# A change to a kernel

A Trainium2 kernel in raw Bass. Each change is traced through the code before it is run; then its result is given, and at the end why.

## The inputs

From the reference program:

~~~python
kernel_name = 'mk_audio_tower_d1_tok_audfeat512_r4_bc9121'
~~~

The reference program's inputs, by name, type and shape:

~~~text
x: float32 [64, 375, 8]
L0_tok_W: float32 [128, 128]
L0_tok_b: float32 [128]
L0_attn_gamma: float32 [128]
L0_attn_beta: float32 [128]
L0_attn_w_qkv: float32 [128, 384]
L0_attn_res_kernel: float32 [8, 1, 33, 1]
L0_attn_w_out: float32 [128, 128]
L0_attn_b_out: float32 [128]
L0_ffn_gate_w: float32 [128, 8]
L0_ffn_gate_b: float32 [8]
L0_ffn_w1: float32 [8, 128, 256]
L0_ffn_b1: float32 [8, 256]
L0_ffn_w2: float32 [8, 256, 128]
L0_ffn_b2: float32 [8, 128]
~~~

## The kernel

This version passes the check below. Parts that the changes do not touch are left out, as marked.

~~~python
import concourse.bass as bass
from concourse import mybir
from contextlib import ExitStack
F32 = mybir.dt.float32
U32 = mybir.dt.uint32
ALU = mybir.AluOpType
ACT = mybir.ActivationFunctionType
AX = mybir.AxisListType
RMAX = bass.bass_isa.ReduceOp.max
B, L, C = 64, 375, 8
PATCH, STRIDE = 16, 8
D = PATCH * C
NP = (L - PATCH) // STRIDE + 1
HEADS, DH = 8, 16
M = D // 2
PAD = -NP % M
KER = 33
ITERS = 6
EXPERTS, HID = 8, 256
EPS = 1e-5
NS = NP + 1
HALF = 64
BB = 8
UN = BB // 2
BLOCKS = B // BB
TT = 120
TILES = BB * NP // TT
BT = TILES * TT
BTP = BT + 8
GR = 4
SL = 2 * UN
NY = NS + DH
BW = SL * NS
PADW = float(PAD) ** 0.5
LAM = 3.0625
MU = LAM / 3.5
# ... lines 37 to 43 stand in the diff
        return
    eng.wait_ge(sem, value)
def wait_apart(eng, met, *waits):
    waits = [(s, v if isinstance(v, int) else eng.to_reg(v)) for s, v in waits]
    eng.wait_ge(*met)
    for s, v in waits:
        wait(eng, s, v)
class Steps:
    def __init__(self, eng, sem, per, met):
        self.eng, self.sem, self.per, self.met, self.base, self.k = eng, sem, per, met, 0, 0
    def start(self, block):
        self.base, self.k = block * self.per, 0
    def done(self, ins, apart=False):
        ins.then_inc(self.sem, 1)
        self.k += 1
        if apart:
            wait_apart(self.eng, self.met, (self.sem, self.base + self.k))
        else:
            self.eng.wait_ge(self.sem, self.base + self.k)
# ... lines 63 to 74 left out
def tower(nc, x, tok_w, tok_b, gamma, beta, w_qkv, res_k, w_out, b_out, gate_w, gate_b, w1, b1, w2, b2,
          consts, scratch, out):
    ctx = ExitStack()
    with ctx:
        def sb(name, shape, dt=F32):
            return ctx.enter_context(nc.sbuf_tensor(name, shape, dt))
        def sem(name):
            return ctx.enter_context(nc.semaphore(name))
        bank = [ctx.enter_context(nc.psum_tensor(f"bank{i}", [128, 512], F32)) for i in range(8)]
        cn = sb("cn", [128, CN_W])
        ident = cn[:, 0:128]
# ... lines 86 to 91 left out
        wout_sb = sb("wout_sb", [D, D])
# ... lines 93 to 95 left out
        bands = sb("bands", [128, HEADS, NS])
        gw_sb = sb("gw_sb", [D, EXPERTS])
        gb_sb = sb("gb_sb", [128, EXPERTS])
        w1_sb = sb("w1_sb", [D, EXPERTS, HID])
# ... lines 100 to 103 left out
        resid = sb("resid", [TT, BLOCKS * TILES, D])
        vals = sb("vals", [128, BLOCKS * UN, D])
        gram = sb("gram", [128, BLOCKS * GR * SL, NY])
# ... lines 107 to 122 left out
        E = [sb(f"E{i}", [128, SL, NS]) for i in range(2)]
        X = [sb(f"X{i}", [128, SL, HALF]) for i in range(2)]
        XT = [sb(f"XT{i}", [128, SL, NY]) for i in range(2)]
        mx = [sb(f"mx{i}", [128, SL]) for i in range(2)]
        r0 = sb("r0", [128, SL])
        cs0 = sb("cs0", [128, SL])
        rs = [sb(f"rs{i}", [128, SL]) for i in range(2)]
        ri = [sb(f"ri{i}", [128, SL]) for i in range(2)]
        rx = [sb(f"rx{i}", [128, SL]) for i in range(2)]
        cmax = sb("cmax", [128, 1])
        den = sb("den", [128, 2])
        den2 = sb("den2", [128, 2])
# ... lines 135 to 151 stand in the diff
        topf = sb("topf", [TT, TILES, 8])
        oh1 = sb("oh1", [TT, TILES, EXPERTS])
        oh2 = sb("oh2", [TT, TILES, EXPERTS])
        dl = sb("dl", [TT, TILES, EXPERTS])
        ex = sb("ex", [TT, TILES, EXPERTS])
# ... lines 157 to 163 stand in the diff
        outb = sb("outb", [TT, TILES, D])
        s_cn, s_wa, s_wb, s_wc = sem("s_cn"), sem("s_wa"), sem("s_wb"), sem("s_wc")
        s_kraw, s_kpad, s_scr, s_band, s_bands = sem("s_kraw"), sem("s_kpad"), sem("s_scr"), sem("s_band"), sem("s_bands")
        s_init, s_psum = sem("s_init"), sem("s_psum")
        s_pat, s_pt, s_patT, s_h, s_h0 = sem("s_pat"), sem("s_pt"), sem("s_patT"), sem("s_h"), sem("s_h0")
        s_mv, s_sd, s_x1, s_res = sem("s_mv"), sem("s_sd"), sem("s_x1"), sem("s_res")
        s_nm, s_nt, s_normT = sem("s_nm"), sem("s_nt"), sem("s_normT")
        s_q, s_k, s_v, s_qk, s_vals, s_vx = sem("s_q"), sem("s_k"), sem("s_v"), sem("s_qk"), sem("s_vals"), sem("s_vx")
        s_s, s_sub, s_ex, s_norm, s_x = sem("s_s"), sem("s_sub"), sem("s_ex"), sem("s_norm"), sem("s_x")
        s_c0, s_mx = sem("s_c0"), sem("s_mx")
        s_xt, s_xte, s_g, s_gram, s_cs = sem("s_xt"), sem("s_xte"), sem("s_g"), sem("s_gram"), sem("s_cs")
# ... lines 175 to 190 stand in the diff
                                                            sem("s_wtt"), sem("s_wT"), sem("s_b2"), sem("s_acc"))
# ... lines 192 to 198 stand in the diff
        def over_blocks(eng, body):
            body(0)
# ... lines 201 to 206 stand in the diff
        def _(sp):
            def load_patches(blk):
                wait(sp, s_pt, blk)
                for t, p, b, n, c in pieces:
                    src = bass.AP(tensor=x.tensor, offset=(blk * BB + b) * (L * C) + n * STRIDE * C,
                                  ap=[[STRIDE * C, c], [1, D]])
                    sp.dma_start(pat[p:p + c, t, :], src).then_inc(s_pat, 16)
# ... lines 214 to 218 left out
            for lo, _ in halves:
                src = bass.AP(tensor=scratch.tensor, offset=0, ap=[[1, NS], [2 * NP + 1, HEADS], [1, NS]])
                sp.dma_start(band[lo:lo + NS, :, :], src).then_inc(s_band, 16)
            load_patches(1)
            with sp.Fori(2, BLOCKS) as blk:
                load_patches(blk)
            out_rows = out.rearrange("b n d -> (b n) d")
            def store(blk):
                sp.wait_ge(s_mix, 8 * blk + 8)
                sp.dma_start(out_rows[bass.ds(blk * BT, BT), :].rearrange("(t p) d -> p t d", p=TT),
                             outb[:, :, :]).then_inc(s_out, 16)
            store(0)
            with sp.Fori(1, BLOCKS) as blk:
                store(blk)
            sp.wait_ge(s_out, 16 * BLOCKS)
        @block.gpsimd
# ... lines 235 to 241 stand in the diff
            pool.wait_ge(s_pat, 16 * len(pieces))
            pool.dma_start(gw_sb[:, :], gate_w).then_inc(s_wc, 16)
            pool.dma_start(gb_sb[:, :], gate_b.partition_broadcast(128)).then_inc(s_wc, 16)
            pool.dma_start(w1_sb[:, :, :], w1.rearrange("e h f -> h e f")).then_inc(s_wc, 16)
# ... lines 246 to 248 left out
            def residual(blk):
                pool.wait_ge(s_h0, blk + 1)
                pool.tensor_tensor(out=h0b[:, :, :], in0=h0[:, :, :],
                                   in1=bout_sb[0:TT, :].unsqueeze(1).broadcast_to([TT, TILES, D]),
                                   op=ALU.add).then_inc(s_hb, 1)
                pool.wait_ge(s_hb, blk + 1)
                pool.wait_ge(s_x1, blk + 1)
                pool.tensor_tensor(out=rows3(resid, blk, TILES), in0=h0b[:, :, :], in1=x1[:, :, :],
                                   op=ALU.add).then_inc(s_res, 1)
            def values(blk, g):
                i = blk * GR + g
                pool.wait_ge(s_vals, blk + 1)
                wait(pool, s_g, i - 1)
                src = vals[:, bass.ds(blk * UN, UN), 2 * DH * g:2 * DH * (g + 1)]
                pool.tensor_copy(XT[g % 2][:, :, NS:NY].rearrange("p (u a) d -> p u a d", a=2),
                                 src.rearrange("p u (a d) -> p u a d", a=2)).then_inc(s_vx, 1)
            def scale_rows(blk, g):
                i = blk * GR + g
                pool.wait_ge(s_norm, i + 1)
                wait(pool, s_xt, i - 1)
                pool.tensor_tensor(out=X[g % 2][:, :, 0:NS], in0=E[g % 2][:, :, :],
                                   in1=rx[g % 2][:, :].unsqueeze(2).broadcast_to([128, SL, NS]),
                                   op=ALU.mult).then_inc(s_x, 1)
                pool.tensor_tensor(out=rowsum[:, bass.ds(i * SL, SL)], in0=rs[g % 2][:, :],
                                   in1=ri[g % 2][:, :], op=ALU.mult).then_inc(s_d2, 1)
            pool.wait_ge(s_init, N_INIT)
            pool.wait_ge(s_wa, 16 * N_WA)
            residual(0)
            def body(blk, more=True):
                for g in range(GR):
                    scale_rows(blk, g)
                    values(blk, g)
                    if g == 2 and more:
                        residual(blk + 1)
            body(0)
            with pool.Fori(1, BLOCKS - 1) as blk:
                body(blk)
# ... lines 286 to 308 stand in the diff
            act.dma_start(tokw_sb[:, :], tok_w).then_inc(s_wa, 16)
            act.dma_start(tokb_sb[:, :], tok_b.partition_broadcast(128)).then_inc(s_wa, 16)
            act.dma_start(gam_sb[:, :], gamma.unsqueeze(1)).then_inc(s_wa, 16)
            act.dma_start(bet_sb[:, :], beta.unsqueeze(1)).then_inc(s_wa, 16)
            act.dma_start(wqkv_sb[:, :], w_qkv).then_inc(s_wa, 16)
            act.dma_start(bout_sb[:, :], b_out.partition_broadcast(128)).then_inc(s_wa, 16)
            act.dma_start(wout_sb[:, :], w_out).then_inc(s_wb, 16)
            def patches(blk):
                act.wait_ge(s_pt, blk + 1)
                wait(act, s_h, blk)
                act.activation(patT[:, 0:BT], bank[0][:, 0:BT], ACT.Copy).then_inc(s_patT, 1)
            def roots(blk):
                act.wait_ge(s_mv, blk + 1)
                act.activation(sd[:, 0, :], mv[:, :, 1], ACT.Sqrt, bias=cn[0:TT, CN_EPS:CN_EPS + 1])
                act.activation(sd[:, 1, :], mv[:, :, 1], ACT.Sqrt, bias=cn[0:TT, CN_EPS2:CN_EPS2 + 1],
                               scale=1.0 + EPS).then_inc(s_sd, 1)
            def normed(blk):
                act.wait_ge(s_nt, blk + 1)
                wait(act, s_v, blk)
                act.activation(normT[:, :, 1:NS], bank[0][:, 0:BT].rearrange("p (b n) -> p b n", b=BB),
                               ACT.Identity, bias=bet_sb[:, 0:1], scale=gam_sb[:, 0:1]).then_inc(s_normT, 1)
            def queries_keys(blk):
                q = bank[2][:, 0:BW].rearrange("p (b n) -> p b n", b=BB)
                act.wait_ge(s_q, blk + 1)
                act.activation(qeo[:, :, 0, :], q, ACT.Copy, scale=cn[:, CN_ME:CN_ME + 1]).then_inc(s_qk, 1)
                act.activation(qeo[:, :, 1, :], q, ACT.Copy, scale=cn[:, CN_MO:CN_MO + 1]).then_inc(s_qk, 1)
                act.wait_ge(s_k, blk + 1)
                act.activation(kT[:, :, :], bank[3][:, 0:BW].rearrange("p (b n) -> p b n", b=BB),
                               ACT.Copy).then_inc(s_qk, 1)
            def values(blk):
                act.wait_ge(s_v, blk + 1)
                act.activation(rows3(vals, blk, UN), bank[0][:, :].rearrange("p (u d) -> p u d", u=UN),
                               ACT.Copy).then_inc(s_vals, 1)
# ... lines 342 to 345 left out
            def xt_out(i, b):
                act.wait_ge(s_xt, i + 1)
                wait(act, s_cs, i - 1)
                wait(act, s_g, i - 1)
                act.activation(XT[b][:, :, 0:NS], turned, ACT.Copy).then_inc(s_xte, 1)
            def gram_out(i):
                act.wait_ge(s_g, i + 1)
                act.activation(rows3(gram, i, SL), bank[7][:, 0:SL * NY].rearrange("p (s n) -> p s n", s=SL),
                               ACT.Copy).then_inc(s_gram, 1)
# ... lines 355 to 357 left out
            act.wait_ge(s_init, N_FIRST)
# ... lines 359 to 385 left out
            with act.Fori(1, BLOCKS - 2) as blk:
                body(blk)
            body(BLOCKS - 2, ahead=False)
            body(BLOCKS - 1, more=False, ahead=False)
            last = BLOCKS * GR - 1
            gram_out(last - 1)
            xt_out(last, last % 2)
            gram_out(last)
            act.wait_ge(s_init, N_INIT)
# ... lines 395 to 426 stand in the diff
                    act.wait_ge(s_up, j + 1)
# ... lines 428 to 458 stand in the diff
                dve.memset(bk[:, :], 0.0).then_inc(s_psum, 1)
            dve.memset(kpad[:, :], 0.0).then_inc(s_kpad, 1)
            dve.wait_ge(s_kraw, 16)
            dve.wait_ge(s_kpad, 1)
            first = NP - KER // 2
            dve.tensor_copy(kpad[:, first:first + KER], kraw[:, :]).then_inc(s_kpad, 1)
# ... lines 465 to 468 left out
            def ln_stats(src, st, m, chain):
# ... lines 470 to 480 left out
            def embed(blk):
                a1.start(blk)
                dve.wait_ge(s_h, blk + 1)
                wait(dve, s_res, blk)
                dve.tensor_tensor(out=h0[:, :, :],
                                  in0=bank[1][0:TT, 0:TILES * D].rearrange("p (t d) -> p t d", t=TILES),
                                  in1=tokb_sb[0:TT, :].unsqueeze(1).broadcast_to([TT, TILES, D]),
                                  op=ALU.add).then_inc(s_h0, 1)
                dve.wait_ge(s_h0, blk + 1)
                ln_stats(lambda t: h0[:, t, :], stats, mv, a1).then_inc(s_mv, 1)
            def norms(blk):
                dve.wait_ge(s_sd, blk + 1)
                a1.done(dve.reciprocal(rstd[:, :, :], sd[:, :, :]))
                wait(dve, s_nt, blk)
# ... lines 495 to 497 left out
            def subtract(i, b):
# ... lines 499 to 502 left out
                wait(dve, s_x, i - 1)
# ... lines 504 to 506 left out
            def normalise(i, b):
# ... lines 508 to 516 left out
                dve.tensor_scalar(e[:, :, 0], e[:, :, 0], PADW, None, ALU.mult).then_inc(s_norm, 1)
                a2.end()
            def columns(i, b):
                dve.wait_ge(s_xte, i + 1)
                dve.reduce_sum(cs0[:, :], XT[b][:, :, 0:NS], AX.X).then_inc(s_c0, 1)
                dve.wait_ge(s_c0, i + 1)
                dve.scalar_tensor_tensor(out=colsum[:, bass.ds(i * SL, SL)], in0=XT[b][:, :, 0],
                                         scalar=PADW - 1.0, in1=cs0[:, :], op0=ALU.mult,
                                         op1=ALU.add).then_inc(s_cs, 1)
# ... lines 526 to 554 left out
            dve.tensor_scalar(den[:, 0:1], cmax[:, :], cn[:, CN_COL:CN_COL + 1], None, ALU.mult).then_inc(s_den, 1)
            dve.wait_ge(s_den2, 1)
            dve.tensor_tensor(out=dprod[:, :], in0=den2[:, 0:1], in1=den2[:, 1:2], op=ALU.mult).then_inc(s_dmax, 1)
            dve.wait_ge(s_dmax, 2)
            dve.reciprocal(drec[:, :], dprod[:, :]).then_inc(s_dmax, 1)
            dve.wait_ge(s_dmax, 3)
            dve.tensor_scalar(lamc[:, :], drec[:, :], LAM, None, ALU.mult).then_inc(s_lamc, 1)
# ... lines 562 to 596 stand in the diff
                ln_apply(xn, lambda t: r[:, t, :], mv2, rstd2).then_inc(s_xn, 1)
# ... lines 598 to 608 stand in the diff
                c2.done(ins)
                dve.tensor_tensor(out=dl[:, :, :], in0=lg[:, :, :], in1=every(top[:, :, 0], EXPERTS),
                                  op=ALU.subtract).then_inc(s_dl, 1)
# ... lines 612 to 617 stand in the diff
                c2.done(dve.tensor_tensor(out=oh2[:, :, :], in0=places, in1=every(topf[:, :, 1], EXPERTS),
                                          op=ALU.is_equal))
                c2.done(dve.tensor_tensor(out=oh1[:, :, :], in0=oh1[:, :, :], in1=oh2[:, :, :], op=ALU.add))
                dve.wait_ge(s_exg, blk + 1)
                c2.done(dve.tensor_tensor(out=em[:, :, :], in0=ex[:, :, :], in1=oh1[:, :, :], op=ALU.mult))
                dve.reduce_sum(es[:, :], em[:, :, :], AX.X).then_inc(s_es, 1)
                dve.wait_ge(s_es, blk + 1)
# ... lines 625 to 671 stand in the diff
                if e == EXPERTS - 1:
                    dst = outb
# ... lines 674 to 705 stand in the diff
                return pe.matmul(out, lhsT, rhs, start=start, stop=stop, skip_group_check=True)
            met = (s_cn, 16)
            pe.wait_ge(s_psum, 8)
            pe.wait_ge(s_init, N_FIRST)
            pe.wait_ge(s_cn, 16)
            def patches(blk):
                pe.wait_ge(s_pat, 16 * len(pieces) * blk + 16 * len(pieces))
                wait(pe, s_vals, blk)
                for t in range(TILES):
                    ins = pe.transpose(bank[0][:, t * TT:(t + 1) * TT], pat[:, t, :], ident[0:TT, 0:TT])
                ins.then_inc(s_pt, 1)
            def embed(blk):
                pe.wait_ge(s_patT, blk + 1)
                wait(pe, s_h0, blk)
# ... lines 720 to 727 left out
            def qkv(blk):
                pe.wait_ge(s_normT, blk + 1)
                rhs = normT[:, :, 0:NS]
                mm(bank[2][:, 0:BW].rearrange("p (b n) -> p b n", b=BB), wqkv_sb[:, 0:D], rhs).then_inc(s_q, 1)
                mm(bank[3][:, 0:BW].rearrange("p (b n) -> p b n", b=BB), wqkv_sb[:, D:2 * D], rhs).then_inc(s_k, 1)
# ... lines 733 to 736 left out
            def scores(blk, g):
# ... lines 738 to 740 left out
                wait(pe, s_sub, i - 1)
# ... lines 742 to 747 left out
            def turn(i, b):
                pe.wait_ge(s_x, i + 1)
                wait(pe, s_xte, i)
# ... lines 751 to 754 left out
            def pair(out_bank, c, t, s, rhs, **flags):
                n = rhs.shape[-1]
                for lo, hi in halves:
                    ins = mm(out_bank[lo:hi, c:c + n], t[lo:hi, s, 0:NS], rhs[lo:hi, :], **flags)
                return ins
# ... lines 760 to 796 left out
            with pe.Fori(1, BLOCKS - 2) as blk:
                body(blk)
            body(BLOCKS - 2, ahead=False)
            body(BLOCKS - 1, more=False, ahead=False)
            last = BLOCKS * GR - 1
            turn(last, last % 2)
            products(last, last % 2)
            pe.wait_ge(s_wc, 16 * N_WC)
            pe.wait_ge(s_wb, 16)
            pe.transpose(bank[6][:, 0:2 * EXPERTS], b1_rows[:, :], ident[0:16, 0:16]).then_inc(s_b1t, 1)
# ... lines 807 to 937 stand in the diff
def shape_constants():
    import numpy as np
    cn = np.zeros((128, CN_W), np.float32)
    cn[:, 0:128] = np.eye(128)
    p = np.arange(128)
    cn[:, CN_ME] = np.where(p // DH % 2 == 0, DH ** -0.5, 0.0)
    cn[:, CN_MO] = np.where(p // DH % 2 == 1, DH ** -0.5, 0.0)
    cn[:, CN_ROW] = np.where(p % HALF == 0, PADW, 1.0)
    cn[:, CN_COL] = np.where(p % HALF == 0, 1.0 / PADW, np.where(p % HALF < NS, 1.0, 0.0))
    cn[:, CN_EPS] = EPS
    cn[:, CN_EPS2] = EPS ** 2
    cn[:, CN_IOTA:CN_IOTA + EXPERTS] = np.arange(EXPERTS)
    return cn
def kernel(**inputs):
# ... lines 952 to 962 left out
    scratch = nc.dram_tensor("scratch", (HEADS, 2 * NP + 1), F32, kind="Internal").ap()
# ... lines 964 to 967 left out
~~~

## The check

Each version is built for the chip and then run in the instruction-level simulator with its race detector on. The run must end, and the outputs must be finite and agree with the reference within bounds. A version can fail by a data race, a semaphore race, a deadlock, NaN or inf, wrong values, a read of memory that it has not written, or a refusal by the build. The simulator fills memory that was never written with NaN and refuses most reads of bytes that still belong to an earlier tile.

## Change 1, to the kernel above

~~~diff
--- before.py
+++ after.py
@@ -37,7 +37,11 @@
 S_SCALE = 1.0 / (3.5 * LAM)
 T_OUT = 0.6875 * LAM / MU
 T_IN = 0.84375 / T_OUT
-WARM_A, WARM_B = 1, 5
+WARM_A, WARM_B, WARM_C = 1, 5, 1
+CUT = (0, 11, 22, 32)
+NG = 3
+SLOTS = GR * SL
+POINTS = 13
 CN_ME, CN_MO, CN_ROW, CN_COL, CN_EPS, CN_EPS2, CN_IOTA, CN_W = 128, 129, 130, 131, 132, 133, 134, 144
 def wait(eng, sem, value):
     if isinstance(value, int) and value <= 0:
@@ -135,17 +139,15 @@
         dprod = sb("dprod", [128, 1])
         drec = sb("drec", [128, 1])
         lamc = sb("lamc", [128, 1])
-        P0 = [sb(f"P0{g}", [128, SL, NS]) for g in range(GR)]
-        P = [sb(f"P{g}", [128, SL, NS]) for g in range(GR)]
-        Y = [sb(f"Y{g}", [128, SL, DH]) for g in range(GR)]
-        W = [sb(f"W{g}", [128, SL, NS]) for g in range(GR)]
-        T = [sb(f"T{g}", [128, SL, NS]) for g in range(GR)]
-        vblk = sb("vblk", [128, UN, D])
+        def part(name):
+            whole = sb(name, [128, SLOTS, NS])
+            return [whole[:, CUT[g]:CUT[g + 1], :] for g in range(NG)]
+        P0, P, Q, W, T = part("P0"), part("P"), part("Q"), part("W"), part("T")
         O = sb("O", [128, UN, D])
         OT = sb("OT", [D, BTP])
         xn = nm
         stats2, mv2, sd2, rstd2 = stats, mv, sd[:, 0, :], rstd[:, 0, :]
-        xnT = sb("xnT", [D, BTP])
+        xnT = [sb(f"xnT{i}", [D, BTP]) for i in range(2)]
         lg = sb("lg", [TT, TILES, EXPERTS])
         top = sb("top", [TT, TILES, 8])
         topi = sb("topi", [TT, TILES, 8], U32)
@@ -157,7 +159,7 @@
         em = sb("em", [TT, TILES, EXPERTS])
         es = sb("es", [TT, TILES])
         er = sb("er", [TT, TILES])
-        wt = sb("wt", [TT, TILES, EXPERTS])
+        wt = [sb(f"wt{i}", [TT, TILES, EXPERTS]) for i in range(2)]
         wT = sb("wT", [EXPERTS, BTP])
         hT = [[sb(f"hT{i}{f}", [128, BTP]) for f in range(2)] for i in range(2)]
         acc = sb("acc", [TT, TILES, D])
@@ -175,16 +177,15 @@
         s_d1, s_d2, s_hb = sem("s_d1"), sem("s_d2"), sem("s_hb")
         s_den, s_den2, s_lamc, s_dd, s_dmax, s_es = (sem("s_den"), sem("s_den2"), sem("s_lamc"), sem("s_dd"),
                                                       sem("s_dmax"), sem("s_es"))
-        s_p0 = [sem(f"s_p0{g}") for g in range(GR)]
-        s_p = [sem(f"s_p{g}") for g in range(GR)]
-        s_pp = [sem(f"s_pp{g}") for g in range(GR)]
-        s_w = [sem(f"s_w{g}") for g in range(GR)]
-        s_t = [sem(f"s_t{g}") for g in range(GR)]
-        s_ww = [sem(f"s_ww{g}") for g in range(GR)]
-        s_y = [sem(f"s_y{g}") for g in range(GR)]
-        s_r = [sem(f"s_r{g}") for g in range(GR)]
-        s_o = [sem(f"s_o{g}") for g in range(GR)]
-        s_vb, s_ot, s_OT, s_pr, s_h1 = sem("s_vb"), sem("s_ot"), sem("s_OT"), sem("s_pr"), sem("s_h1")
+        s_p0 = [sem(f"s_p0{g}") for g in range(NG)]
+        s_p = [sem(f"s_p{g}") for g in range(NG)]
+        s_pp = [sem(f"s_pp{g}") for g in range(NG)]
+        s_w = [sem(f"s_w{g}") for g in range(NG)]
+        s_qs = [sem(f"s_qs{g}") for g in range(NG)]
+        s_t = [sem(f"s_t{g}") for g in range(NG)]
+        s_ww = [sem(f"s_ww{g}") for g in range(NG)]
+        s_r, s_o = sem("s_r"), sem("s_o")
+        s_ot, s_OT, s_pr, s_h1 = sem("s_ot"), sem("s_OT"), sem("s_pr"), sem("s_h1")
         s_b1t, s_b1 = sem("s_b1t"), sem("s_b1")
         s_mv2, s_sd2, s_xn, s_xnt, s_xnT = sem("s_mv2"), sem("s_sd2"), sem("s_xn"), sem("s_xnt"), sem("s_xnT")
         s_gt, s_dl, s_exg, s_wt, s_wtt, s_wT, s_b2, s_acc = (sem("s_gt"), sem("s_dl"), sem("s_exg"), sem("s_wt"),
@@ -192,7 +193,7 @@
         s_up, s_hT, s_dn, s_mix, s_d3, s_d4, s_out = (sem("s_up"), sem("s_hT"), sem("s_dn"), sem("s_mix"), sem("s_d3"),
                                                sem("s_d4"), sem("s_out"))
         N_WA, N_WC = 6, 6
-        N_FIRST, N_INIT = 4, 11
+        N_FIRST, N_INIT = 4, 12
         halves = [(0, NS), (HALF, HALF + NS)]
         pieces = patch_pieces()
         block = ctx.enter_context(nc.Block())
@@ -201,6 +202,13 @@
             with eng.Fori(1, BLOCKS - 1) as blk:
                 body(blk)
             body(BLOCKS - 1)
+        def ffn_of(blk):
+            return blk - 2 if 0 <= blk - 2 < BLOCKS else None
+        def chain_of(blk):
+            return blk - 1 if 0 <= blk - 1 < BLOCKS else None
+        UPS = {0: 0, 1: 1, 2: 2, 4: 3, 6: 4, 7: 5, 8: 6, 10: 7}
+        DOWNS = {2: 0, 3: 1, 5: 2, 6: 3, 8: 4, 9: 5, 11: 6, 12: 7}
+        MIXES = {3: 0, 4: 1, 6: 2, 7: 3, 9: 4, 10: 5, 11: 6, 12: 7}
         def rows3(ap, blk, n):
             return ap[:, bass.ds(blk * n, n), :]
         @block.sync
@@ -235,7 +243,7 @@
         def _(pool):
             for t in (normT[:, :, :], patT[:, BT:BTP], X[0][:, :, :], X[1][:, :, :]):
                 pool.memset(t, 0.0).then_inc(s_init, 1)
-            for t in (xnT[:, BT:BTP], OT[:, BT:BTP], wT[:, BT:BTP], hT[0][0][:, BT:BTP], hT[0][1][:, BT:BTP],
+            for t in (xnT[0][:, BT:BTP], xnT[1][:, BT:BTP], OT[:, BT:BTP], wT[:, BT:BTP], hT[0][0][:, BT:BTP], hT[0][1][:, BT:BTP],
                       hT[1][0][:, BT:BTP], hT[1][1][:, BT:BTP]):
                 pool.memset(t, 0.0).then_inc(s_init, 1)
             pool.wait_ge(s_wa, 16 * N_WA)
@@ -286,23 +294,24 @@
             body(BLOCKS - 1, False)
             pool.wait_ge(s_den, 2)
             pool.partition_all_reduce(den2[:, :], den[:, :], 128, RMAX).then_inc(s_den2, 1)
-            def block_values(blk):
-                for g in range(GR):
-                    wait(pool, s_r[g], blk)
-                    pool.tensor_copy(Y[g][:, :, :], rows3(gram, blk * GR + g, SL)[:, :, NS:NY]).then_inc(s_y[g], 1)
-                wait(pool, s_r[GR - 1], blk)
-                pool.tensor_copy(vblk[:, :, :], rows3(vals, blk, UN)).then_inc(s_vb, 1)
             def next_p(blk):
-                for g in range(GR):
-                    wait(pool, s_t[g], ITERS * (blk - 1) + 1)
-                    src = rows3(gram, blk * GR + g, SL)
-                    scale = lamc[:, 0:1].unsqueeze(2).broadcast_to([128, SL, NS])
-                    pool.tensor_tensor(out=P0[g][:, :, :], in0=src[:, :, 0:NS], in1=scale, op=ALU.mult).then_inc(s_p0[g], 1)
-            block_values(0)
+                for g in range(NG):
+                    lo, hi = blk * SLOTS + CUT[g], blk * SLOTS + CUT[g + 1]
+                    pool.tensor_tensor(out=P0[g], in0=gram[:, lo:hi, 0:NS],
+                                       in1=lamc[:, 0:1].unsqueeze(2).broadcast_to([128, hi - lo, NS]),
+                                       op=ALU.mult).then_inc(s_p0[g], 1)
+            def linear_terms(n):
+                for g in range(NG):
+                    pool.wait_ge(s_qs[g], n + 1)
+                    pool.wait_ge(s_w[g], n + 1)
+                    wait(pool, s_p[g], n)
+                    pool.tensor_tensor(out=T[g], in0=Q[g], in1=W[g], op=ALU.subtract).then_inc(s_t[g], 1)
             pool.wait_ge(s_lamc, 1)
-            with pool.Fori(1, BLOCKS) as blk:
-                next_p(blk)
-                block_values(blk)
+            for blk in range(BLOCKS):
+                for k in range(ITERS):
+                    linear_terms(blk * ITERS + k)
+                    if k == 1 and blk + 1 < BLOCKS:
+                        next_p(blk + 1)
         @block.scalar
         def _(act):
             act.dma_start(cn[:, :], consts).then_inc(s_cn, 16)
@@ -395,32 +404,33 @@
             act.wait_ge(s_b1t, 1)
             act.activation(b1_sb[:, :], bank[6][:, 0:2 * EXPERTS], ACT.Copy).then_inc(s_b1, 1)
             act.wait_ge(s_lamc, 1)
-            def first_p(blk):
-                for g in range(GR):
-                    src = rows3(gram, blk * GR + g, SL)
-                    act.activation(P0[g][:, :, :], src[:, :, 0:NS], ACT.Copy, scale=lamc[:, 0:1]).then_inc(s_p0[g], 1)
+            def first_p():
+                for g in range(NG):
+                    act.activation(P0[g], gram[:, CUT[g]:CUT[g + 1], 0:NS], ACT.Copy,
+                                   scale=lamc[:, 0:1]).then_inc(s_p0[g], 1)
+            def scaled(blk, k):
+                n = blk * ITERS + k
+                for g in range(NG):
+                    if k == 0:
+                        act.wait_ge(s_p0[g], blk + 1)
+                    else:
+                        act.wait_ge(s_p[g], n)
+                    wait(act, s_t[g], n)
+                    act.activation(Q[g], (P if k else P0)[g], ACT.Copy, scale=T_IN).then_inc(s_qs[g], 1)
             def root2(blk):
                 act.wait_ge(s_mv2, blk + 1)
                 act.activation(sd2[:, :], mv2[:, :, 1], ACT.Sqrt, bias=cn[0:TT, CN_EPS:CN_EPS + 1]).then_inc(s_sd2, 1)
-            def xn_out(blk, bk=0):
+            def xn_out(blk):
                 act.wait_ge(s_xnt, blk + 1)
-                wait(act, s_up, 16 * blk)
-                act.activation(xnT[:, 0:BT], bank[bk][:, 0:BT], ACT.Copy).then_inc(s_xnT, 1)
+                act.activation(xnT[blk % 2][:, 0:BT], bank[3][:, 0:BT], ACT.Copy).then_inc(s_xnT, 1)
             def gate_exp(blk):
                 act.wait_ge(s_dl, blk + 1)
                 act.activation(ex[:, :, :], dl[:, :, :], ACT.Exp).then_inc(s_exg, 1)
-            def attention_rows(blk, bk=4):
+            def attention_rows(blk):
                 act.wait_ge(s_ot, blk + 1)
                 act.activation(OT[:, 0:BT].rearrange("p (b n) -> p b n", b=BB),
-                               bank[bk][:, :].rearrange("p (b n) -> p b n", b=BB)[:, :, 1:NS],
+                               bank[3][:, :].rearrange("p (b n) -> p b n", b=BB)[:, :, 1:NS],
                                ACT.Copy).then_inc(s_OT, 1)
-            def b_body(blk, before=True, last=False):
-                if before:
-                    attention_rows(blk - 1)
-                if last:
-                    root2(0)
-                    xn_out(0, 6)
-                    gate_exp(0)
             def relus(blk, e):
                 for f in range(2):
                     j = blk * 16 + 2 * e + f
@@ -428,31 +438,28 @@
                     wait(act, s_dn, blk * 8 + e - 1)
                     act.activation(hT[e % 2][f][:, 0:BT], bank[4 + f][:, 0:BT], ACT.Relu,
                                    bias=b1_sb[:, 2 * e + f:2 * e + f + 1]).then_inc(s_hT, 1)
-            first_p(0)
-            b_body(0, False)
-            with act.Fori(1, BLOCKS - 1) as blk:
-                b_body(blk)
-            b_body(BLOCKS - 1, last=True)
-            def c_body(blk, more=True, first=False):
-                relus(blk, 0)
-                if first:
-                    attention_rows(BLOCKS - 1, 0)
-                relus(blk, 1)
+            def turned_weights(blk):
                 act.wait_ge(s_wtt, blk + 1)
-                act.activation(wT[:, 0:BT], bank[2][0:EXPERTS, 0:BT], ACT.Copy).then_inc(s_wT, 1)
-                relus(blk, 2)
-                relus(blk, 3)
-                if more:
-                    root2(blk + 1)
-                for e in range(4, EXPERTS):
-                    relus(blk, e)
-                if more:
-                    xn_out(blk + 1)
-                    gate_exp(blk + 1)
-            c_body(0, first=True)
-            with act.Fori(1, BLOCKS - 1) as blk:
-                c_body(blk)
-            c_body(BLOCKS - 1, False)
+                act.activation(wT[:, 0:BT], bank[3][0:EXPERTS, 0:BT], ACT.Copy).then_inc(s_wT, 1)
+            first_p()
+            for blk in range(BLOCKS + 2):
+                c, d = chain_of(blk), ffn_of(blk)
+                for j in range(POINTS):
+                    if j % 2 == 0 and j < 2 * ITERS and blk < BLOCKS:
+                        scaled(blk, j // 2)
+                    if d is not None and j in UPS:
+                        relus(d, UPS[j])
+                    if c is not None:
+                        if j == 0:
+                            attention_rows(c)
+                        elif j == 2:
+                            root2(c)
+                        elif j == 4:
+                            xn_out(c)
+                        elif j == 6:
+                            gate_exp(c)
+                        elif j == 9:
+                            turned_weights(c)
         @block.vector
         def _(dve):
             for bk in bank:
@@ -562,35 +569,35 @@
             dve.wait_ge(s_band, 16 * 2)
             for lo, hi in halves:
                 dve.tensor_scalar(bands[lo:hi, :, :], band[lo:hi, :, ::-1], LAM, None, ALU.mult).then_inc(s_bands, 1)
-            def psum3(k, n):
-                return bank[k][:, 0:SL * n].rearrange("p (s n) -> p s n", s=SL)
-            def step(blk, k, src):
-                c = blk * ITERS + k
-                for g in range(GR):
-                    dve.wait_ge(s_pp[g], c + 1)
-                    dve.scalar_tensor_tensor(out=W[g][:, :, :], in0=psum3(g, NS), scalar=S_SCALE,
-                                             in1=src[g][:, :, :], op0=ALU.mult, op1=ALU.subtract).then_inc(s_w[g], 1)
-                    dve.wait_ge(s_w[g], c + 1)
-                    dve.scalar_tensor_tensor(out=T[g][:, :, :], in0=src[g][:, :, :], scalar=T_IN, in1=W[g][:, :, :],
-                                             op0=ALU.mult, op1=ALU.subtract).then_inc(s_t[g], 1)
-                for g in range(GR):
-                    dve.wait_ge(s_ww[g], c + 1)
-                    dve.wait_ge(s_t[g], c + 1)
-                    dve.scalar_tensor_tensor(out=P[g][:, :, :], in0=T[g][:, :, :], scalar=T_OUT, in1=psum3(g, NS),
+            def squared(g):
+                return bank[g][:, 0:(CUT[g + 1] - CUT[g]) * NS].rearrange("p (s n) -> p s n", n=NS)
+            def first_half(blk, k):
+                n = blk * ITERS + k
+                for g in range(NG):
+                    dve.wait_ge(s_pp[g], n + 1)
+                    dve.scalar_tensor_tensor(out=W[g], in0=squared(g), scalar=S_SCALE, in1=(P if k else P0)[g],
+                                             op0=ALU.mult, op1=ALU.subtract).then_inc(s_w[g], 1)
+            def second_half(blk, k):
+                n = blk * ITERS + k
+                for g in range(NG):
+                    dve.wait_ge(s_t[g], n + 1)
+                    dve.wait_ge(s_ww[g], n + 1)
+                    dve.scalar_tensor_tensor(out=P[g], in0=T[g], scalar=T_OUT, in1=squared(g),
                                              op0=ALU.mult, op1=ALU.subtract).then_inc(s_p[g], 1)
-            def h1(blk, bk=5):
+            def h1(blk):
                 dve.wait_ge(s_pr, blk + 1)
-                r = rows3(resid, blk, TILES)
-                dve.tensor_tensor(out=r, in0=bank[bk][0:TT, 0:TILES * D].rearrange("p (t d) -> p t d", t=TILES),
+                r = resid[:, blk * TILES:(blk + 1) * TILES, :]
+                dve.tensor_tensor(out=r, in0=bank[3][0:TT, 0:TILES * D].rearrange("p (t d) -> p t d", t=TILES),
                                   in1=r, op=ALU.add).then_inc(s_h1, 1)
             c1 = Steps(dve, s_d3, 2, (s_cn, 16))
             c2 = Steps(dve, s_d4, 8, (s_cn, 16))
             def third_stats(blk):
                 c1.start(blk)
-                r = rows3(resid, blk, TILES)
+                r = resid[:, blk * TILES:(blk + 1) * TILES, :]
+                dve.wait_ge(s_h1, blk + 1)
                 ln_stats(lambda t: r[:, t, :], stats2, mv2, c1).then_inc(s_mv2, 1)
             def third_norm(blk):
-                r = rows3(resid, blk, TILES)
+                r = resid[:, blk * TILES:(blk + 1) * TILES, :]
                 dve.wait_ge(s_sd2, blk + 1)
                 c1.done(dve.reciprocal(rstd2[:, :], sd2[:, :]))
                 wait(dve, s_xnt, blk)
@@ -598,11 +605,11 @@
                 c1.end()
             def every(ap, n):
                 return ap.unsqueeze(2).broadcast_to([TT, TILES, n])
-            def gate(blk, bk=1):
+            def gate(blk):
                 c2.start(blk)
                 dve.wait_ge(s_gt, blk + 1)
                 c2.done(dve.tensor_tensor(
-                    out=lg[:, :, :], in0=bank[bk][0:TT, 0:TILES * EXPERTS].rearrange("p (t e) -> p t e", t=TILES),
+                    out=lg[:, :, :], in0=bank[3][0:TT, 0:TILES * EXPERTS].rearrange("p (t e) -> p t e", t=TILES),
                     in1=gb_sb[0:TT, :].unsqueeze(1).broadcast_to([TT, TILES, EXPERTS]), op=ALU.add), True)
                 for t in range(TILES):
                     ins = dve.max(top[:, t, :], lg[:, t, :])
@@ -612,6 +619,7 @@
                 for t in range(TILES):
                     ins = dve.max_index(topi[:, t, :], top[:, t, :], lg[:, t, :])
                 c2.done(ins)
+            def gate_rest(blk):
                 c2.done(dve.tensor_copy(topf[:, :, :], topi[:, :, :]))
                 places = cn[0:TT, CN_IOTA:CN_IOTA + EXPERTS].unsqueeze(1).broadcast_to([TT, TILES, EXPERTS])
                 dve.tensor_tensor(out=oh1[:, :, :], in0=places, in1=every(topf[:, :, 0], EXPERTS), op=ALU.is_equal)
@@ -625,47 +633,26 @@
                 c2.done(dve.reciprocal(er[:, :], es[:, :]))
                 c2.end()
             def gate_weights(blk):
-                wait(dve, s_mix, 8 * blk)
-                dve.tensor_tensor(out=wt[:, :, :], in0=em[:, :, :], in1=every(er[:, :], EXPERTS),
+                dve.tensor_tensor(out=wt[blk % 2][:, :, :], in0=em[:, :, :], in1=every(er[:, :], EXPERTS),
                                   op=ALU.mult).then_inc(s_wt, 1)
             def attention_out(blk):
-                for g in range(GR):
-                    dve.wait_ge(s_r[g], blk + 1)
-                    dve.tensor_scalar(
-                        O[:, :, 2 * DH * g:2 * DH * (g + 1)].rearrange("p u (a d) -> p u a d", a=2),
-                        bank[4 + g][:, 0:BW].rearrange("p (u a n) -> p u a n", u=UN, a=2)[:, :, :, NS - DH:NS],
-                        1.0 / LAM, None, ALU.mult).then_inc(s_o[g], 1)
-            def b_body(blk, before=True, last=False):
-                step(blk, 0, P0)
-                if before:
-                    h1(blk - 1)
-                if last:
-                    third_stats(0)
-                    third_norm(0)
-                    step(blk, 1, P)
-                    gate(0, 7)
-                    gate_weights(0)
-                with dve.Fori(2 if last else 1, ITERS) as k:
-                    step(blk, k, P)
-                attention_out(blk)
-            b_body(0, False)
-            with dve.Fori(1, BLOCKS - 1) as blk:
-                b_body(blk)
-            b_body(BLOCKS - 1, last=True)
+                dve.wait_ge(s_r, blk + 1)
+                dve.tensor_scalar(O[:, :, :].rearrange("p u (g x) -> p g u x", g=GR),
+                                  bank[0][:, :].rearrange("p (g u x) -> p g u x", g=GR, u=UN),
+                                  1.0 / LAM, None, ALU.mult).then_inc(s_o, 1)
             def add_bias(blk):
                 dve.wait_ge(s_b2, blk + 1)
-                dve.wait_ge(s_mix, 8 * blk + 4)
-                dve.tensor_tensor(out=acc[:, :, :], in0=bank[3][0:TT, 0:TILES * D].rearrange("p (t d) -> p t d", t=TILES),
-                                  in1=acc[:, :, :], op=ALU.add).then_inc(s_acc, 1)
+                r = resid[:, blk * TILES:(blk + 1) * TILES, :]
+                dve.tensor_tensor(out=r, in0=bank[3][0:TT, 0:TILES * D].rearrange("p (t d) -> p t d", t=TILES),
+                                  in1=r, op=ALU.add).then_inc(s_acc, 1)
             def mix(blk, e):
                 j = blk * EXPERTS + e
                 dve.wait_ge(s_dn, j + 1)
                 before = acc
                 if e == 0:
                     dve.wait_ge(s_wt, blk + 1)
-                    before = rows3(resid, blk, TILES)
-                elif e == 4:
                     dve.wait_ge(s_acc, blk + 1)
+                    before = resid[:, blk * TILES:(blk + 1) * TILES, :]
                 else:
                     dve.wait_ge(s_mix, j)
                 dst = acc
@@ -674,32 +661,34 @@
                     wait(dve, s_out, 16 * blk)
                 y = bank[6 + e % 2][0:TT, 0:TILES * D].rearrange("p (t d) -> p t d", t=TILES)
                 for t in range(TILES):
-                    ins = dve.scalar_tensor_tensor(out=dst[:, t, :], in0=y[:, t, :], scalar=wt[:, t, e:e + 1],
+                    ins = dve.scalar_tensor_tensor(out=dst[:, t, :], in0=y[:, t, :], scalar=wt[blk % 2][:, t, e:e + 1],
                                                    in1=before[:, t, :], op0=ALU.mult, op1=ALU.add)
                 ins.then_inc(s_mix, 1)
-            def c_body(blk, more=True, first=False):
-                mix(blk, 0)
-                if first:
-                    h1(BLOCKS - 1, 1)
-                    dve.wait_ge(s_h1, BLOCKS)
-                if more:
-                    third_stats(blk + 1)
-                for e in range(1, 4):
-                    mix(blk, e)
-                add_bias(blk)
-                if more:
-                    third_norm(blk + 1)
-                for e in range(4, 7):
-                    mix(blk, e)
-                if more:
-                    gate(blk + 1)
-                mix(blk, 7)
-                if more:
-                    gate_weights(blk + 1)
-            c_body(0, first=True)
-            with dve.Fori(1, BLOCKS - 1) as blk:
-                c_body(blk)
-            c_body(BLOCKS - 1, False)
+            for blk in range(BLOCKS + 2):
+                c, d = chain_of(blk), ffn_of(blk)
+                for j in range(POINTS):
+                    if blk < BLOCKS:
+                        if j == 2 * ITERS:
+                            attention_out(blk)
+                        elif j % 2 == 0:
+                            first_half(blk, j // 2)
+                        else:
+                            second_half(blk, j // 2)
+                    if d is not None and j in MIXES:
+                        mix(d, MIXES[j])
+                    if c is not None:
+                        if j == 2:
+                            h1(c)
+                            third_stats(c)
+                        elif j == 3:
+                            third_norm(c)
+                        elif j == 6:
+                            gate(c)
+                        elif j == 7:
+                            gate_rest(c)
+                            gate_weights(c)
+                        elif j == 11:
+                            add_bias(c)
         @block.tensor
         def _(pe):
             def mm(out, lhsT, rhs, start=True, stop=True):
@@ -807,131 +796,115 @@
             for _ in range(WARM_B):
                 mm(bank[5][:, :], ident, w1_sb[:, 0:2, :].rearrange("p e f -> p (e f)"))
             def squares(g, t):
-                for s in range(SL):
-                    ins = pair(bank[g], s * NS, t, s, t[:, s, :])
+                for s in range(CUT[g + 1] - CUT[g]):
+                    ins = pair(bank[g], s * NS, t[g], s, t[g][:, s, :])
                 return ins
             def p_squares(blk, k):
-                for g in range(GR):
-                    wait_apart(pe, met, (s_p[g], blk * ITERS + k))
-                    squares(g, P[g]).then_inc(s_pp[g], 1)
+                for g in range(NG):
+                    if k == 0:
+                        if g == 0 and blk:
+                            pe.wait_ge(s_o, blk)
+                        wait_apart(pe, met, (s_p0[g], blk + 1))
+                    else:
+                        wait_apart(pe, met, (s_p[g], blk * ITERS + k))
+                    squares(g, P if k else P0).then_inc(s_pp[g], 1)
             def w_squares(blk, k):
-                for g in range(GR):
+                for g in range(NG):
                     wait_apart(pe, met, (s_w[g], blk * ITERS + k + 1))
-                    squares(g, W[g]).then_inc(s_ww[g], 1)
-            def first_squares(blk):
-                for g in range(GR):
-                    wait_apart(pe, met, (s_p0[g], blk + 1))
-                    squares(g, P0[g]).then_inc(s_pp[g], 1)
-            def turn_out(blk, bk=4):
-                for g in range(GR):
-                    pe.wait_ge(s_o[g], blk + 1)
+                    squares(g, W).then_inc(s_ww[g], 1)
+            def turn_out(blk):
+                wait_apart(pe, met, (s_o, blk + 1), (s_acc, blk))
                 for u in range(UN):
-                    ins = pe.transpose(bank[bk][:, u * 128:(u + 1) * 128], O[:, u, :], ident)
+                    ins = pe.transpose(bank[3][:, u * 128:(u + 1) * 128], O[:, u, :], ident)
                 ins.then_inc(s_ot, 1)
-            def project(blk, bk=5):
-                pe.wait_ge(s_OT, blk + 1)
-                for t in range(TILES):
-                    ins = mm(bank[bk][:, t * D:(t + 1) * D], OT[:, t * TT:t * TT + 128], wout_sb[:, :])
+            def project(blk):
+                wait_apart(pe, met, (s_OT, blk + 1))
+                for t in range(TILES):
+                    ins = mm(bank[3][:, t * D:(t + 1) * D], OT[:, t * TT:t * TT + 128], wout_sb[:, :])
                 ins.then_inc(s_pr, 1)
-            def third_norm(blk, bk=0):
-                pe.wait_ge(s_xn, blk + 1)
-                for t in range(TILES):
-                    ins = pe.transpose(bank[bk][:, t * TT:(t + 1) * TT], xn[:, t, :], ident[0:TT, 0:TT])
+            def third_norm(blk):
+                wait_apart(pe, met, (s_xn, blk + 1))
+                for t in range(TILES):
+                    ins = pe.transpose(bank[3][:, t * TT:(t + 1) * TT], xn[:, t, :], ident[0:TT, 0:TT])
                 ins.then_inc(s_xnt, 1)
-            def gate(blk, bk=1):
-                pe.wait_ge(s_xnT, blk + 1)
-                for t in range(TILES):
-                    ins = mm(bank[bk][:, t * EXPERTS:(t + 1) * EXPERTS], xnT[:, t * TT:t * TT + 128], gw_sb[:, :])
+            def gate(blk):
+                wait_apart(pe, met, (s_xnT, blk + 1))
+                for t in range(TILES):
+                    ins = mm(bank[3][:, t * EXPERTS:(t + 1) * EXPERTS], xnT[blk % 2][:, t * TT:t * TT + 128], gw_sb[:, :])
                 ins.then_inc(s_gt, 1)
             def results(blk):
                 for g in range(GR):
-                    wait_apart(pe, met, (s_p[g], ITERS * blk + ITERS), (s_y[g], blk + 1), (s_vb, blk + 1),
-                               (s_h1, blk), (s_o[g], blk))
                     for s in range(SL):
-                        pair(bank[4 + g], s * NS + NS - DH, P[g], s, Y[g][:, s, :], start=(s == 0), stop=False)
+                        j = g * SL + s
+                        if j in CUT:
+                            wait_apart(pe, met, (s_p[CUT.index(j)], ITERS * blk + ITERS))
+                        b = max(i for i in range(NG) if CUT[i] <= j)
+                        pair(bank[0], j * DH, P[b], j - CUT[b], gram[:, blk * SLOTS + j, NS:NY],
+                             start=(j == 0), stop=False)
                     for lo, hi in halves:
                         for a in range(2):
                             h = 2 * g + a
-                            dst = bank[4 + g][lo:hi, 0:BW].rearrange("p (u a n) -> p u a n", u=UN, a=2)
-                            ins = mm(dst[:, :, a, NS - DH:NS], bands[lo:hi, h, :], vblk[lo:hi, :, h * DH:(h + 1) * DH],
-                                     start=False, stop=True)
-                    ins.then_inc(s_r[g], 1)
-            def b_body(blk, before=True, last=False):
-                first_squares(blk)
-                if before:
-                    turn_out(blk - 1)
-                w_squares(blk, 0)
-                if before:
-                    project(blk - 1)
-                if last:
-                    p_squares(blk, 1)
-                    third_norm(0, 6)
-                    w_squares(blk, 1)
-                    gate(0, 7)
-                with pe.Fori(2 if last else 1, ITERS) as k:
-                    p_squares(blk, k)
-                    w_squares(blk, k)
-                if last:
-                    pe.wait_ge(s_dl, 1)
-                results(blk)
+                            dst = bank[0][lo:hi, g * SL * DH:(g + 1) * SL * DH].rearrange("p (u a n) -> p u a n", u=UN, a=2)
+                            ins = mm(dst[:, :, a, :], bands[lo:hi, h, :],
+                                     vals[lo:hi, blk * UN:(blk + 1) * UN, h * DH:(h + 1) * DH], start=False, stop=True)
+                ins.then_inc(s_r, 1)
             pe.wait_ge(s_bands, 2)
             pe.wait_ge(s_init, N_INIT)
             pe.wait_ge(s_psum, 8 + GR)
-            b_body(0, False)
-            with pe.Fori(1, BLOCKS - 1) as blk:
-                b_body(blk)
-            b_body(BLOCKS - 1, last=True)
             def up(blk, e):
                 for f in range(2):
-                    wait(pe, s_hT, blk * 16 + 2 * e + f - 1)
-                    mm(bank[4 + f][:, 0:BT], w1_sb[:, e, f * 128:(f + 1) * 128], xnT[:, 0:BT]).then_inc(s_up, 1)
+                    wait_apart(pe, met, (s_xnT, blk + 1), (s_hT, blk * 16 + 2 * e + f - 1))
+                    mm(bank[4 + f][:, 0:BT], w1_sb[:, e, f * 128:(f + 1) * 128], xnT[blk % 2][:, 0:BT]).then_inc(s_up, 1)
             def weights(blk):
-                pe.wait_ge(s_wt, blk + 1)
-                for t in range(TILES):
-                    ins = pe.transpose(bank[2][0:EXPERTS, t * TT:(t + 1) * TT], wt[:, t, :], ident[0:TT, 0:TT])
+                wait_apart(pe, met, (s_wt, blk + 1))
+                for t in range(TILES):
+                    ins = pe.transpose(bank[3][0:EXPERTS, t * TT:(t + 1) * TT], wt[blk % 2][:, t, :], ident[0:TT, 0:TT])
                 ins.then_inc(s_wtt, 1)
             def second_bias(blk):
-                pe.wait_ge(s_wT, blk + 1)
-                wait(pe, s_acc, blk)
+                wait_apart(pe, met, (s_wT, blk + 1))
                 for t in range(TILES):
                     ins = mm(bank[3][:, t * D:(t + 1) * D], wT[:, t * TT:t * TT + 128], b2_sb[:, :])
                 ins.then_inc(s_b2, 1)
             def down(blk, e):
                 j = blk * EXPERTS + e
-                pe.wait_ge(s_hT, 2 * j + 2)
-                wait(pe, s_mix, j - 1)
+                wait_apart(pe, met, (s_hT, 2 * j + 2), (s_mix, j - 1))
                 for t in range(TILES):
                     for f in range(2):
                         ins = mm(bank[6 + e % 2][:, t * D:(t + 1) * D], hT[e % 2][f][:, t * TT:t * TT + 128],
                                  w2_sb[:, 2 * e + f, :], start=(f == 0), stop=(f == 1))
                 ins.then_inc(s_dn, 1)
-            def c_body(blk, more=True, first=False):
-                if first:
-                    for g in range(2):
-                        pe.wait_ge(s_o[g], BLOCKS)
-                up(blk, 0)
-                if first:
-                    turn_out(BLOCKS - 1, 0)
-                up(blk, 1)
-                if first:
-                    project(BLOCKS - 1, 1)
-                down(blk, 0)
-                weights(blk)
-                up(blk, 2)
-                second_bias(blk)
-                down(blk, 1)
-                for e in range(3, EXPERTS):
-                    up(blk, e)
-                    if more and e == 6:
-                        third_norm(blk + 1)
-                    down(blk, e - 1)
-                if more:
-                    gate(blk + 1)
-                down(blk, EXPERTS - 1)
-            c_body(0, first=True)
-            with pe.Fori(1, BLOCKS - 1) as blk:
-                c_body(blk)
-            c_body(BLOCKS - 1, False)
+            def warm():
+                for _ in range(WARM_C):
+                    mm(bank[5][:, :], ident, w1_sb[:, 0:2, :].rearrange("p e f -> p (e f)"))
+            for blk in range(BLOCKS + 2):
+                c, d = chain_of(blk), ffn_of(blk)
+                for j in range(POINTS):
+                    if blk < BLOCKS:
+                        if j == 2 * ITERS:
+                            results(blk)
+                        elif j % 2 == 0:
+                            p_squares(blk, j // 2)
+                        else:
+                            w_squares(blk, j // 2)
+                    if d is not None and j in DOWNS:
+                        down(d, DOWNS[j])
+                    if d is not None and j in UPS:
+                        up(d, UPS[j])
+                    if blk < 2:
+                        warm()
+                    if c is not None:
+                        if j == 0:
+                            turn_out(c)
+                        elif j == 1:
+                            project(c)
+                        elif j == 4:
+                            third_norm(c)
+                        elif j == 5:
+                            gate(c)
+                        elif j == 9:
+                            weights(c)
+                        elif j == 10:
+                            second_bias(c)
 _INS = ['x', 'L0_tok_W', 'L0_tok_b', 'L0_attn_gamma', 'L0_attn_beta', 'L0_attn_w_qkv', 'L0_attn_res_kernel',
         'L0_attn_w_out', 'L0_attn_b_out', 'L0_ffn_gate_w', 'L0_ffn_gate_b', 'L0_ffn_w1', 'L0_ffn_b1',
         'L0_ffn_w2', 'L0_ffn_b2']
~~~

### Trace

1. Hunks in order.
- Constants: `CUT = (0, 11, 22, 32)`, `NG = 3`, `SLOTS = 32`, `POINTS = 13`, `WARM_C`.
- P0, P, Q, W, T become slices of [128, 32, 46] tensors. Y and vblk are removed. `xnT` and `wt` are doubled.
- Semaphores are per NG, with `s_qs` new and `s_r`, `s_o` single. `N_INIT = 12`. The tables UPS, DOWNS, MIXES are new.
- Pool: one more memset, `next_p` without its wait, new `linear_terms`.
- Act: `scaled` is new, chain copies read bank 3, and the loop is unrolled over 10 blocks × 13 points.
- DVE: `first_half`, `second_half`, `add_bias` into `resid`, `attention_out` from bank 0.
- PE: squares in banks 0–2, results in bank 0, chain in bank 3, `warm` into bank 5.

2. Counts and sizes. NP = 45, NS = 46, BT = 360. Memsets are 4 + 8 = 12, which equals `N_INIT`. The widest group has 11·46 = 506 columns, within 512. `results` uses 32·16 = 512 columns. SBUF grows by Q (5888 B) and one xnT (1472 B), and loses Y and vblk (4096 B). The total cannot be formed from the printed lines. Pool operands are all SBUF.

3. P0 reuse. Can `next_p(blk+1)` overwrite P0 under a reader?
- It follows `linear_terms(6·blk+1)`, which waits on `s_qs[g]` ≥ 6·blk+2 and `s_w[g]` ≥ 6·blk+2. This covers the Act and DVE reads at k = 0.
- `s_w` at k = 0 follows `s_pp`, so the PE read is finished too.
- DVE's read of the new P0 follows `s_pp`, which PE raises after `(s_p0[g], blk + 1)`.

4. Q, T, W, P.
- Q: `wait(act, s_t[g], n)` orders it after pool's previous read.
- T: `wait(pool, s_p[g], n)` orders it after DVE's read.
- W(n): for k > 0 it follows `s_pp` n+1, then `s_p` n, then `s_t` n and `s_ww` n. For k = 0 and blk > 0, PE waits on `s_o` ≥ blk, which follows `s_r`, and `results` waited on all three `s_p` ≥ 6·blk.
- P(n): it follows `s_t` n+1, which follows the Act read through `s_qs`.
- P at k = 0 of the next block against the `results` read: closed by DVE's own wait on `s_r` in `attention_out`.
- T = T_IN·P − W, as before.

5. Banks 0–2. `w_squares` waits on `s_w`, the DVE read of the bank. `p_squares` waits on `s_p`. `results` waits on `s_p[0]` at j = 0 before writing bank 0, and on the other two at j = 11 and 22.

6. Flags in `results`. With j = 0, `start=True` runs on partitions 0–45 and 64–109, so quadrants 0–1 and 2–3. The Trainium skill, PSUM — Partial Sum Buffer, states that a first matmul clears the written bits of the whole bank on the quadrants it writes, and that later matmuls overwrite where the bit is clear. So j = 1..31 overwrite, and the band matmuls add on columns just written. The slot order j = g·8 + u·2 + a matches `p (g u x)` in `attention_out`. Partitions 46–63 hold the memset or earlier finite data, and `attention_rows` takes only columns 1:46 of each 64.

7. Bank 3 chain for block c.
- `turn_out` waits on `(s_acc, blk)`, the last read by the prior block.
- `project` waits on `s_OT`.
- `third_norm` waits on `s_xn`, which follows `s_h1`.
- `gate` waits on `s_xnT`.
- `weights` waits on `s_wt`, which follows the `lg` read through the c2 steps.
- `second_bias` waits on `s_wT`.

Every hand-over of the bank has its wait. For c = 0, `s_acc` 0 is skipped, and bank 3's last earlier reader is the kT copy, which precedes `s_lamc`.

8. O. `attention_out(blk)` writes O, which `turn_out(blk-1)` read at j = 0. `s_r` comes from later PE matmuls. The Trainium skill, TensorE: Matmul & The Clock Gate, says matmuls complete in program order, which closes it. OT(c) follows `s_ot`, a PE increment later than `project(c-1)`. wT is closed the same way through `s_wtt`.

9. Dropped waits on the doubled buffers.
- `xn_out(c)` overwrites the xnT read by `up(c-2)`. Those ups ran in the previous outer block, before `third_norm(c)` raises `s_xnt`.
- `gate_weights(c)` overwrites the `wt` read by `mix(c-2, 7)` on DVE. `mix(c-1, 1)` at j = 4 of the current block waits on `s_mix` ≥ 8(c−1)+1, ahead of j = 7, so it is covered.
- `mix(d, 0)` writes `acc` after `mix(d-1, 7)` read it, with no direct `s_mix` wait. It does wait on `s_dn` ≥ 8d+1. `up(d, 0)` and `down(d, 0)` wait only on `s_mix` ≥ 8d−1, so this path does not cover it.
- Another path does. `attention_out` follows `mix(d-1, 6)` and precedes `mix(d-1, 7)`, while `first_half` at j = 0 follows it. `second_half` at j = 1 waits on `s_t`, which follows that `s_w`. The Trainium skill, PSUM — Partial Sum Buffer, gives the DVE queue as strict FIFO. At blk = 8, `h1` and `s_h1` play this role.
- At blk = 9 (d = 7) no instruction stands between `mix(6, 7)` and `mix(7, 0)`. This is a same-engine write after read. The old code always had `gate_weights` in between, with a wait on `s_mix`, which is now removed. The operand order is read of acc[:, 2] last, then write of acc[:, 0] first, on one FIFO engine. Whether the detector accepts that is not settled by the printed lines.

10. `warm` into bank 5 for blk < 2. It runs without waits. The last earlier reader is in lines left out, and the existing `WARM_B` matmuls already hit bank 5 ahead of it. The first `up(0, 0)` comes at blk = 2, after every warm in PE order, so no relu overlaps. `b1_sb` is read from bank 6 before `down(0, 0)`, via `s_hT`. The Act write of `b1_sb` precedes the relus through `s_p0` and later waits.

11. Deadlock by points, middle block.
- j = 0: PE runs squares, up 0, `turn_out`. Act runs `scaled`, relus 0, `attention_rows`.
- j = 2: PE down 0 needs `s_hT`, which is done. DVE runs `h1` after `project` (j = 1). Act runs `root2` after relus 2, whose `s_dn` ≥ 8d+1 comes from down 0, issued before up 2.
- j = 4: PE `p_squares(2)` needs `second_half` at j = 3. `third_norm` is DVE j = 3.
- Down e needs `mix(e-2)`: down 2 (j5) needs mix 0 (j3), down 3 (j6) mix 1 (j4), down 4 (j8) mix 2 (j6), down 5 (j9) mix 3 (j7), down 6 (j11) mix 4 (j9), down 7 (j12) mix 5 (j10).
- Relu e needs `down(e-2)`, always earlier.
- j = 6: DVE `gate` raises `s_dl`, Act runs `gate_exp`, and `gate_rest` follows at j = 7.
- j = 12: `mix 7` follows `attention_out`, `results`, then down 7.

No dependency points backwards. The `s_out` waits follow the stores.

12. Values. `add_bias` now adds b2·w into `resid` after `third_norm` read it, ordered by `s_xn` → PE → `s_b2`. `mix(0)` waits on `s_acc`. The sum is unchanged.

13. Weighing. No certain fault was found. The riskiest accesses are bank 0's reuse, closed by `pe.wait_ge(s_o, blk)`, and the `acc` write after read in the final block, ordered only by the DVE queue. The forecast is a pass, with a data race as the main alternative.

Verdict before the run: it passes the check (chance of passing: 62 in 100).

### Result

The version failed with a data race.

~~~text
RaceCondition: Single-core race (core 0)
WRITE(acc) without proper synchronization with prior op READ(acc) which is DVE instruction #1108, but this WRITE is only synchronized with DVE instructions through #1107.
Prior Instruction I-3987 : DVE TensorScalarPtr wait:S[s_out]>=96 out=[dt.float32@outb_set:[[384, 120], [1, 128]]] in=[dt.float32@bank7_set:[[512, 120], [1, 128]], dt.float32@wt0_set+7:[[24, 120], [1, 1]], dt.float32@acc_set:[[384, 120], [1, 128]]] op0=AluOpType.mult reverse0=False op1=AluOpType.add reverse1=False apply_transpose=False is_tensor_scalar_addr=False is_scalar_tensor_tensor=True is_tensor_tensor_scan=False negate_second_output=False 
Current Instruction I-3993 : DVE TensorScalarPtr wait:S[s_acc]>=8 out=[dt.float32@acc_set:[[384, 120], [1, 128]]] in=[dt.float32@bank6_set:[[512, 120], [1, 128]], dt.float32@wt1_set:[[24, 120], [1, 1]], dt.float32@resid_set+2688:[[3072, 120], [1, 128]]] op0=AluOpType.mult reverse0=False op1=AluOpType.add reverse1=False apply_transpose=False is_tensor_scalar_addr=False is_scalar_tensor_tensor=True is_tensor_tensor_scan=False negate_second_output=False 
~~~

## Trying a fix

Step 9 found this fault: the message's READ(acc), with `s_out` >= 96, is the first tile of `mix(6, 7)`, and the WRITE(acc), with `s_acc` >= 8, is that of `mix(7, 0)`. Its `e == 0` branch needs a wait for `s_mix` to reach `j`, here 56.

~~~diff
--- before.py
+++ after.py
@@ -651,4 +651,5 @@
                 before = acc
                 if e == 0:
+                    wait(dve, s_mix, j)
                     dve.wait_ge(s_wt, blk + 1)
                     dve.wait_ge(s_acc, blk + 1)
~~~

`mix(6, 7)` raises `s_mix` to 56 on its last tile, so the new wait orders all its reads of `acc` before `mix(7, 0)` writes. For block 0 the helper skips the wait, and every count waited for comes from earlier DVE work, so no deadlock arises. No memory or semaphore is added. The race came in the last outer block, after nearly everything else had run; a fault in the remaining mixes or in the values is the main risk. Chance of passing: 90 in 100.

The patched version passed the check.

The run confirms that the added wait removes the reported race and that the simulator check holds to the end; it was not run on a chip. The patch cures the fault. In the last outer block `mix(7, 0)` can no longer issue until `mix(6, 7)` has finished. Earlier blocks already had a covering wait. A second `acc` buffer would be another repair, at the price of space.

## Why change 1 failed

The rule behind the message: under this check, a DVE compute instruction's write after an earlier DVE compute instruction's read of the same bytes needs a wait or an explicit drain that covers the read. In the kernel before the change, `wait(dve, s_mix, 8 * blk)` in `gate_weights` gave that cover, and the change removed it.

Harm on a chip is unsettled. The Trainium skill, VectorE: DVE Perf Modes, measures stale reads for same-engine read-after-write, which is not this order.

The trace in hindsight. Step 9 had the exact pair and the removed wait, then stopped at "not settled by the printed lines". Step 13 forecast a pass for an access "ordered only by the DVE queue", so queue order was taken as protection without a check. The printed code showed the convention: `dve.wait_ge(s_mix, j)` for every other `e`, `Steps.done`, and the removed wait itself.

The order that step 9 gives, `acc[:, 2]` read last and `acc[:, 0]` written first, is true, but those two tiles share no bytes. The reported pair is tile 0 read and tile 0 written. Step 9 falsely gave `up(d, 0)` a wait on `s_mix`, but `up` waits on `s_xnT` and `s_hT`. It left out the branch's wait on `s_acc`: `add_bias(7)` stands at `j` = 11 of `blk` = 8, after `mix(6, 6)` and ahead of `mix(6, 7)`, so that wait reaches further than `s_dn` and still stops short.

Its path for the earlier blocks holds, because `second_half` and, at `blk` = 8, `third_stats` wait on counts that follow later DVE work. The patched version adds its wait there too, so its pass does not test that path alone.

Step 2 left the second `wt` (3·8·4 = 96 B) out of the SBUF growth, which has no part in this failure.

To carry over. When a raw Bass change removes a same-engine wait or interleaves loops, run the drain trips by hand, where the neighbouring work drops out. Under this check, treat a buffer rewritten on the same engine as a race unless the writer is ordered behind an explicit drain or a semaphore count that covers the last read, whether that read or a later compute instruction raised it.
